# A change to a kernel

A Trainium2 kernel in raw Bass. Each change is traced through the code before it is run; then its result is given, and at the end why.

## The inputs

From the reference program:

~~~python
kernel_name = 'mk_conv_preact_d2_conv_nchw384_r4_29048f'
_drawn_inputs = setup_inputs
def setup_inputs(seed: int=0):
    np.random.seed(seed)
    _w = jnp.asarray
    def _rec_inputs():
        import jax
        import jax.numpy as jnp
        _gk = jax.random.key(seed)
        x = -0.0002221 + 1 * jax.random.normal(jax.random.fold_in(_gk, 1), (4, 96, 32, 32), jnp.float32)
        return x
    x = _rec_inputs()
    def _L0_conv_setup():
        import jax, jax.numpy as jnp
        import numpy as np
        NUM_HEADS = 8
        EPS = 1e-12
        def _l2norm(t):
            n = jnp.sqrt(jnp.sum(t * t, axis=-1, keepdims=True))
            return t / jnp.maximum(n, EPS)
        key = jax.random.key(seed)
        ks = jax.random.split(key, 4)
        c = 96
        x = jax.random.normal(ks[0], (4, c, 32, 32), dtype=jnp.float32)
        qkv_w = jax.random.normal(ks[1], (3 * c, c), dtype=jnp.float32) * (1.0 / np.sqrt(c))
        proj_w = jax.random.normal(ks[2], (c, c), dtype=jnp.float32) * (1.0 / np.sqrt(c))
        proj_b = jax.random.normal(ks[3], (c,), dtype=jnp.float32) * 0.01
        temperature = jnp.ones((NUM_HEADS, 1, 1), dtype=jnp.float32)
        return {'x': x, 'qkv_w': qkv_w, 'proj_w': proj_w, 'proj_b': proj_b, 'temperature': temperature}
    _L0_conv_all = _L0_conv_setup()
    _L0_conv_in = {k: v for k, v in _L0_conv_all.items() if k in ('qkv_w', 'proj_w', 'proj_b', 'temperature')}
    del _L0_conv_all
    def _L1_conv_setup():
        import jax, jax.numpy as jnp
        import numpy as np
        B, DIM, H, W = (2, 96, 64, 64)
        HID = DIM * 1
        P = 8
        key = jax.random.key(seed)
        k0, k1, k2, k3, k4 = jax.random.split(key, 5)
        x = jax.random.normal(k0, (B, DIM, H, W), jnp.float32)
        fft_filter = jax.random.normal(k1, (HID, P, P // 2 + 1), jnp.float32)
        w_in = jax.random.normal(k2, (HID, DIM), jnp.float32) * (1.0 / np.sqrt(DIM))
        w_dw = jax.random.normal(k3, (HID, 1, 3, 3), jnp.float32) * (1.0 / 3.0)
        w_out = jax.random.normal(k4, (DIM, HID // 2), jnp.float32) * (1.0 / np.sqrt(HID // 2))
        return {'x': x, 'fft_filter': fft_filter, 'w_in': w_in, 'w_dw': w_dw, 'w_out': w_out}
    _L1_conv_all = _L1_conv_setup()
    _L1_conv_in = {k: v for k, v in _L1_conv_all.items() if k in ('fft_filter', 'w_in', 'w_dw', 'w_out')}
    del _L1_conv_all
    return {'x': x, 'L0_conv_qkv_w': _L0_conv_in['qkv_w'], 'L0_conv_proj_w': _L0_conv_in['proj_w'], 'L0_conv_proj_b': _L0_conv_in['proj_b'], 'L0_conv_temperature': _L0_conv_in['temperature'], 'L1_conv_fft_filter': _L1_conv_in['fft_filter'], 'L1_conv_w_in': _L1_conv_in['w_in'], 'L1_conv_w_dw': _L1_conv_in['w_dw'], 'L1_conv_w_out': _L1_conv_in['w_out']}
def setup_inputs(seed=0):
    import zlib
    import numpy as np
    out = dict(_drawn_inputs(seed))
    spreads = {'L0_conv_temperature': (1.0, 0.6)}
    factors = {'L0_conv_proj_b': 6.22}
    for name, (base, spread) in spreads.items():
        noise = np.random.default_rng([zlib.crc32(name.encode()), seed]).standard_normal(out[name].shape)
        drawn = base * np.exp(spread * noise) if base else spread * noise
        out[name] = jnp.asarray(drawn.astype(out[name].dtype))
    for name, factor in factors.items():
        out[name] = (out[name] * factor).astype(out[name].dtype)
    return out
~~~

## The kernel

This version passes the check below. Parts that the changes do not touch are left out, as marked.

~~~python
import math
from contextlib import ExitStack
import numpy as np
import concourse.bass as bass
from concourse import mybir
ALU = mybir.AluOpType
ACT = mybir.ActivationFunctionType
AX = mybir.AxisListType
F32 = mybir.dt.float32
B, C, H, W = 4, 96, 32, 32
PIX = H * W
C1 = C + 1
HEADS = 8
HD = C // HEADS
GROUP = C // 32
EPS = 1e-5
L2_EPS = 1e-12
P = 8
FREQ = P * P
HALF = PIX // 2
STRIP = 128
STRIPS = HALF // STRIP
GATED = C // 2
# ... lines 24 to 31 stand in the diff
def frequencies():
    own = [(0, 0), (0, 4), (4, 0), (4, 4)]
    pairs = [(ky, kx) for kx in (1, 2, 3) for ky in range(P)] + [(ky, kx) for kx in (0, 4) for ky in (1, 2, 3)]
    return own, pairs
def basis():
    own, pairs = frequencies()
    y, x = np.meshgrid(np.arange(P), np.arange(P), indexing="ij")
    waves, back = [], []
    for ky, kx in own:
        waves.append(np.cos(2 * math.pi * (ky * y + kx * x) / P))
        back.append(1 / FREQ)
    for ky, kx in pairs:
        for wave in (np.cos, np.sin):
            waves.append(wave(2 * math.pi * (ky * y + kx * x) / P))
            back.append(2 / FREQ)
    return np.stack([w.ravel() for w in waves], 1), np.array(back)
# ... lines 48 to 52 left out
def filter_selection():
# ... lines 54 to 56 left out
    for f, (ky, kx) in enumerate(keys):
# ... lines 58 to 63 left out
K_MASK, K_BACK, K_SEL = 336, 432, 560
K_ALL = 688
W_QK, W_V, W_VT, W_PROJ, W_IN, W_IDENT, W_BIAS, W_TEMP = 0, 192, 288, 384, 480, 576, 672, 673
W_ALL = 674
L_FILTER, L_OUT, L_DW = 0, 96, 192
L_ALL = 192 + TAPS
def constants():
    waves, back = basis()
    out = np.zeros((128, K_ALL), np.float32)
    out[:LANES, K_IDENT:K_IDENT + LANES] = np.eye(LANES)
    out[:C, K_GROUP:K_GROUP + C] = np.kron(np.eye(C // GROUP), np.full((GROUP, GROUP), 1 / (GROUP * PIX)))
    out[:C, K_MASK:K_MASK + C] = MASKED * (1 - np.kron(np.eye(HEADS), np.ones((HD, HD))))
    out[:, K_DFT:K_DFT + 128] = both_patches(waves)
    out[:, K_BACK:K_BACK + 128] = both_patches((waves * back).T)
    out[:P * (P // 2 + 1), K_SEL:K_SEL + 128] = filter_selection()
    return out
# ... lines 80 to 122 stand in the diff
    with ExitStack() as ctx:
        def sb(name, shape):
            return ctx.enter_context(nc.sbuf_tensor(name, shape, F32))
        def sem(name):
            return ctx.enter_context(nc.semaphore(name))
        X = sb("X", [C, B, PIX])
        XT = sb("XT", [STRIP, B, 2 * STRIPS, C1])
        XF = sb("XF", [C1, B, PIX])
# ... lines 131 to 136 stand in the diff
        WTS = sb("WTS", [C1, W_ALL])
        LATE = sb("LATE", [128, L_ALL])
        FREAL = sb("FREAL", [2 * FREQ, C])
        DIAG = sb("DIAG", [LANES, max(PE_TAPS), LANES])
        ONES = sb("ONES", [C1, 1])
        POWER = sb("POWER", [C, 2])
        WARM = sb("WARM", [1, 2])
        ST = sb("ST", [C1, B, 12])
        NEGMEAN, NEGVAR, VAR, RSTD, SHIFT, BIAS, RQ, NMAX, SUM, RSUM, V2E, R2 = range(12)
        G = sb("G", [C1, B, C1 + 1])
        DUMP = sb("DUMP", [C, C])
        WA = sb("WA", [C1, B, 2 * C])
        U = sb("U", [C, B, 1])
        TK = sb("TK", [C1, B, C])
        QQ = sb("QQ", [C1, B, 2 * C])
        NRM = sb("NRM", [C, B, 2])
        RN = sb("RN", [C, B, 2])
        KL = sb("KL", [C, B, C])
        LM = sb("LM", [C, B, C])
        PR = sb("PR", [C, B, C])
        PJ = sb("PJ", [C, B, C])
        Q1 = sb("Q1", [C, B, C])
        M = sb("M", [C, B, C1])
        AT = sb("AT", [C1, B, C])
        AGA = sb("AGA", [C1, B, C])
        S2 = sb("S2", [C, B, 2])
        V2 = sb("V2", [C, B, 1])
        WI = sb("WI", [C1, B, C])
        BT = sb("BT", [C1, B, C])
        def col(b, which):
            return ST[0:C, b, which:which + 1]
        CH = [ctx.enter_context(nc.psum_tensor(f"CH{i}", [128, 512], F32)) for i in range(2)]
# ... lines 169 to 174 stand in the diff
        pool_set = sem("pool_set")
        diag_set, filter_sum, filter_set = sem("diag_set"), sem("filter_sum"), sem("filter_set")
# ... lines 177 to 198 stand in the diff
        @block.sync
        def _(sp):
            sp.dma_start(XT[:, 0], xT[0]).then_inc(xt_in[0], 16)
            for b in range(1, B):
                sp.dma_start(XT[:, b], xT[b]).then_inc(xt_in[b], 16)
            for b in range(B):
                sp.dma_start(X[:, b, :], x[b]).then_inc(x_in[b], 16)
            for step in ACT_ORDER:
                if step[0] == "final":
                    _, b, h = step
                    sp.wait_ge(a_free, through(A_STEPS, step))
                    sp.dma_start(out[b][:, HALF * h:HALF * (h + 1)],
                                 X[:, b, HALF * h:HALF * (h + 1)]).then_inc(stored, 16)
            sp.wait_ge(stored, 16 * 2 * B)
        @block.gpsimd
        def _(pool):
            nc.gpsimd.memset(POWER[:], -0.5).then_inc(pool_set, 1)
            nc.gpsimd.memset(ONES[:], 1.0).then_inc(pool_set, 1)
            pool.wait_ge(pool_set, 2)
            nc.gpsimd.memset(ST[C:C1, :, RSTD:RSTD + 1], 1.0).then_inc(pool_set, 1)
            pool.wait_ge(pool_set, 3)
            nc.gpsimd.memset(WI[C:C1, :, :], 0.0).then_inc(pool_set, 1)
            pool.wait_ge(pool_set, 4)
            nc.gpsimd.memset(Z[:, :, :, GATED:GELU_AT].rearrange("p b s z -> p (b s) z"),
                             0.0).then_inc(pool_set, 1)
            nc.gpsimd.memset(PAD[:, :, 0::H + 1, :], 0.0).then_inc(pool_set, 1)
# ... lines 225 to 241 stand in the diff
            act.dma_start(WTS[:], weights).then_inc(weights_in, 16)
            act.dma_start(CST[:, K_EARLY:K_ALL], consts[:, K_EARLY:K_ALL]).then_inc(late_in, 16)
            act.dma_start(LATE[:], late).then_inc(late_in, 16)
            act.wait_ge(pool_set, 1)
            nc.scalar.activation(WARM[:, 0:1], POWER[0:1, 0:1], ACT.Exp)
            n = 0
            for step in ACT_ORDER:
                b = step[1]
                if step[0] in ("spec", "back", "final"):
                    h = step[2]
# ... lines 252 to 254 left out
                    bias, func = 0.0, ACT.Copy
                    if step[0] == "spec":
                        dst, src = XF[:, b, HALF * h:HALF * (h + 1)], bank[0:C1, :]
                    elif step[0] == "back":
                        if b == 0 and h == 0:
                            act.wait_ge(pool_set, 7)
                        dst = PAD[:, b, 1 + ROWS * h:1 + ROWS * (h + 1), 1:1 + W]
                        src = bank[0:LANES, :].rearrange("c (y x) -> c y x", x=W)
                    else:
                        act.wait_ge(bias_set, b + 1)
                        dst, src = X[:, b, HALF * h:HALF * (h + 1)], bank[0:C, :]
                        bias, func = col(b, BIAS), ACT.Identity
                    nc.scalar.activation(dst, src, func, bias=bias).then_inc(a_free, 1)
                elif step[0] == "softmax":
# ... lines 269 to 277 stand in the diff
        def _(dve):
            done = [0]
            def then(ins):
                done[0] += 1
                ins.then_inc(v_done, 1)
                dve.wait_ge(v_done, done[0])
# ... lines 284 to 293 stand in the diff
                    else:
                        dve.wait_ge(diagonal_set, b)
                    v.scalar_tensor_tensor(DUMP[:], G[0:C, b, 0:C], 1.0, CST[0:C, K_IDENT:K_IDENT + C],
                                           ALU.mult, ALU.mult,
# ... lines 298 to 310 stand in the diff
                    v.tensor_scalar(WA[0:C, b, :], WTS[0:C, W_QK:W_QK + 2 * C], col(b, RSTD), None,
                                    ALU.mult).then_inc(scaled_set, 1)
# ... lines 313 to 319 stand in the diff
                    dve.wait_ge(late_in, 16 * 2)
                    for t in range(max(PE_TAPS)):
                        v.tensor_scalar(DIAG[:, t, :], CST[0:LANES, K_IDENT:K_IDENT + LANES], LATE[0:LANES, L_DW + t:L_DW + t + 1],
                                        None, ALU.mult).then_inc(diag_set, 1)
                elif name == "project":
                    dve.wait_ge(qk_sum, b + 1)
                    dve.wait_ge(scaled_set, b + 1)
                    dve.wait_ge(wa_set, b + 1)
                    v.tensor_copy(TK[:, b, :], ps[0:C1, C:2 * C]).then_inc(qk_set, 1)
                    v.tensor_tensor(QQ[:, b, :], WA[:, b, :], ps[0:C1, 0:2 * C], ALU.mult).then_inc(qk_set, 1)
                elif name == "logits":
                    dve.wait_ge(logit_sum, b + 1)
# ... lines 332 to 338 stand in the diff
                elif name == "softmax":
                    dve.wait_ge(turned_sum, b + 1)
                    dve.wait_ge(rq_set, b + 1)
                    if b == 0:
                        dve.wait_ge(late_in, 16 * 2)
                    then(v.scalar_tensor_tensor(LM[:, b, :], ps[0:C, 288:288 + C], col(b, RQ),
                                                CST[0:C, K_MASK:K_MASK + C], ALU.mult, ALU.add))
                    v.tensor_reduce(col(b, NMAX), LM[:, b, :], AX.X, ALU.max, negate=True).then_inc(logit_set, 1)
                elif name == "attend":
                    dve.wait_ge(exp_set, b + 1)
                    then(v.reciprocal(col(b, RSUM), col(b, SUM)))
                    v.tensor_scalar(PJ[:, b, :], WTS[0:C, W_PROJ:W_PROJ + C], col(b, RSUM), None, ALU.mult).then_inc(attn_set, 1)
                elif name == "q1":
                    dve.wait_ge(q1_sum, b + 1)
                    v.tensor_copy(Q1[:, b, :], ps[0:C, 0:C]).then_inc(q1_set, 1)
                elif name == "mix":
                    dve.wait_ge(m_sum, b + 1)
                    if b == 0:
                        dve.wait_ge(pool_set, 3)
                    v.scalar_tensor_tensor(AT[:, b, :], ps[0:C1, 192:192 + C], ST[:, b, RSTD:RSTD + 1],
                                           WTS[:, W_IDENT:W_IDENT + C], ALU.mult, ALU.add).then_inc(at_set, 1)
                    v.tensor_copy(M[:, b, 0:C], ps[0:C, 288:288 + C]).then_inc(m_set, 1)
                    v.tensor_tensor(col(b, BIAS), ps[0:C, 384:385], WTS[0:C, W_BIAS:W_BIAS + 1],
                                    ALU.add).then_inc(bias_set, 1)
                elif name == "second":
                    dve.wait_ge(ag_sum, b + 1)
                    dve.wait_ge(at_set, b + 1)
                    v.tensor_tensor(AGA[:, b, :], AT[:, b, :], ps[0:C1, 0:C], ALU.mult).then_inc(aga_set, 1)
                elif name == "square":
                    dve.wait_ge(square_sum, b + 1)
# ... lines 369 to 381 stand in the diff
                    dve.wait_ge(bt_sum, b + 1)
                    dve.wait_ge(wi_set, b + 1)
                    if b == 0:
                        dve.wait_ge(pool_set, 4)
                    v.scalar_tensor_tensor(BT[:, b, :], ps[0:C1, 96:96 + C], ST[:, b, RSTD:RSTD + 1],
                                           WI[:, b, :], ALU.mult, ALU.add).then_inc(bt_set, 1)
                elif name == "filter":
                    h, n = step[2], through(V_STEPS, step)
                    dve.wait_ge(v_full, n)
                    if b == 0 and h == 0:
                        dve.wait_ge(filter_set, 1)
                    zs = Z[:, b, STRIPS * h:STRIPS * (h + 1), :]
                    for first, at in ((0, 0), (GATED, GELU_AT)):
                        ins = v.tensor_tensor(
                            zs[:, :, at:at + GATED],
                            VB[(n - 1) % 2][:, 0:STRIPS * C].rearrange("p (s c) -> p s c", c=C)[
                                :, :, first:first + GATED],
                            FREAL[:, first:first + GATED].unsqueeze(1).broadcast_to([2 * FREQ, STRIPS, GATED]),
                            ALU.mult)
# ... lines 401 to 417 stand in the diff
                elif name == "gate":
                    h = step[2]
                    dve.wait_ge(gelu_set, through(GELU_STEPS, ("gelu", b, h)))
                    part = slice(HALF * h, HALF * (h + 1))
                    v.tensor_tensor(GT[:, b, part], GE[:, b, part], ACC[0:GATED, b, part],
                                    ALU.mult).then_inc(gate_set, 1)
        @block.tensor
        def _(pe):
            def mm(o, lhsT, rhs, start=True, stop=True):
                return nc.tensor.matmul(o, lhsT, rhs, start=start, stop=stop)
            ident = CST[0:C, K_IDENT:K_IDENT + C]
# ... lines 429 to 435 stand in the diff
                    if n > 2:
                        pe.wait_ge(a_free, n - 2)
                    if name == "spec":
                        pe.wait_ge(xt_in[b], 16)
                        if b == 0 and h == 0:
                            pe.wait_ge(early_in, 16)
                        for s in range(STRIPS):
                            ins = mm(bank[0:C1, STRIP * s:STRIP * (s + 1)], XT[:, b, STRIPS * h + s, :],
                                     CST[:, K_DFT:K_DFT + 128])
                    elif name == "back":
                        pe.wait_ge(v_free, through(V_STEPS, ("filter", b, h)))
                        if b == 0 and h == 0:
                            pe.wait_ge(pool_set, 5)
                        rows = bank[0:LANES, :].rearrange("c (y s x) -> c s y x", s=STRIPS, x=P)
                        for s in range(STRIPS):
                            ins = mm(rows[:, s], Z[:, b, STRIPS * h + s, :], CST[:, K_BACK:K_BACK + 128])
                    else:
# ... lines 453 to 469 stand in the diff
                    pe.wait_ge(gram_set, b + 1)
# ... lines 471 to 487 stand in the diff
                elif name == "project":
                    pe.wait_ge(scaled_set, b + 1)
                    pe.wait_ge(wa_set, b + 1)
                    pe.wait_ge(u_set, b + 1)
                    mm(ps[0:C1, 0:2 * C], G[:, b, 0:C1], WA[:, b, :]).then_inc(qk_sum, 1)
                elif name == "logits":
                    pe.wait_ge(qk_set, 2 * (b + 1))
                    if b == 0:
                        pe.wait_ge(pool_set, 2)
                    mm(ps[0:C, 384:385], QQ[:, b, 0:C], ONES[:])
                    mm(ps[0:C, 385:386], QQ[:, b, C:2 * C], ONES[:])
                    mm(ps[0:C, 192:192 + C], TK[:, b, :], WA[:, b, 0:C]).then_inc(logit_sum, 1)
                elif name == "softmax":
                    pe.wait_ge(kl_set, b + 1)
                    mm(ps[0:C, 288:288 + C], KL[:, b, :], ident).then_inc(turned_sum, 1)
                elif name == "attend":
                    pe.wait_ge(attn_set, b + 1)
                    mm(ps[0:C, 0:C], PR[:, b, :], PJ[:, b, :]).then_inc(q1_sum, 1)
                elif name == "mix":
                    pe.wait_ge(q1_set, b + 1)
                    mm(ps[0:C, 192:192 + C], WTS[0:C, W_V:W_V + C], Q1[:, b, :])
                    mm(ps[C:C1, 192:192 + C], U[:, b, :], Q1[:, b, :])
                    mm(ps[0:C, 288:288 + C], Q1[:, b, :], WTS[0:C, W_V:W_V + C])
                    mm(ps[0:C, 384:385], Q1[:, b, :], U[:, b, :]).then_inc(m_sum, 1)
                elif name == "second":
                    pe.wait_ge(at_set, b + 1)
                    pe.wait_ge(bias_set, b + 1)
                    mm(ps[0:C, 386:387], AT[:, b, :], G[:, b, C:C1])
                    mm(ps[0:C1, 0:C], G[:, b, 0:C1], AT[:, b, :]).then_inc(ag_sum, 1)
                elif name == "square":
                    pe.wait_ge(aga_set, b + 1)
# ... lines 519 to 525 stand in the diff
                    pe.wait_ge(wi_set, b + 1)
                    mm(ps[0:C1, 96:96 + C], M[:, b, :], WI[0:C, b, :]).then_inc(bt_sum, 1)
                elif name == "filter":
                    h, n = step[2], through(V_STEPS, step)
                    pe.wait_ge(bt_set, b + 1)
                    pe.wait_ge(a_free, through(A_STEPS, ("spec", b, h)))
                    pe.wait_ge(filter_set, 1)
                    if n > 2:
                        pe.wait_ge(v_free, n - 2)
                    for s in range(STRIPS):
                        at = HALF * h + STRIP * s
                        ins = mm(VB[(n - 1) % 2][:, C * s:C * (s + 1)], XF[:, b, at:at + STRIP], BT[:, b, :])
                    ins.then_inc(v_full, 1)
# ... lines 539 to 550 stand in the diff
                                 PAD[:, b, ROWS * h + dy:ROWS * (h + 1) + dy, dx:dx + W],
                                 start=(t == 0), stop=(t == PE_TAPS[b] - 1))
                    ins.then_inc(conv_sum, 1)
def kernel(**inputs):
    import concourse.bacc as bacc
    from concourse.bass_utils import run_bass_kernel_spmd
    f32 = np.float32
    qkv = np.asarray(inputs["L0_conv_qkv_w"])
    gates_first = np.r_[GATED:C, 0:GATED]
    x = np.asarray(inputs["x"]).reshape(B, C, 2, ROWS, STRIPS, P).transpose(0, 1, 2, 4, 3, 5)
    weights = np.zeros((C1, W_ALL), f32)
    weights[:C, W_QK:W_QK + 2 * C] = qkv[:2 * C].T
    weights[:C, W_V:W_V + C] = qkv[2 * C:]
    weights[:C, W_VT:W_VT + C] = qkv[2 * C:].T
# ... lines 565 to 573 left out
    late[:GATED, L_OUT:L_OUT + C] = np.asarray(inputs["L1_conv_w_out"]).T
    taps = np.asarray(inputs["L1_conv_w_dw"]).reshape(C, TAPS)
    late[:GATED, L_DW:L_DW + TAPS] = taps[GATED:]
    late[GELU_AT:LANES, L_DW:L_DW + TAPS] = taps[:GATED]
    xT = np.ones((B, STRIP, 2 * STRIPS, C1), f32)
    xT[..., :C] = x.reshape(B, C, 2 * STRIPS, STRIP).transpose(0, 3, 2, 1)
    arrays = {
        "x": x.reshape(B, C, PIX),
# ... lines 582 to 590 left out
    out = nc.dram_tensor("out", [B, C, PIX], F32, kind="ExternalOutput").ap()
# ... lines 592 to 594 left out
    return got.reshape(B, C, 2, STRIPS, ROWS, P).transpose(0, 1, 2, 4, 3, 5).reshape(B, C, H, W)
~~~

## The check

Each version is built for the chip and then run in the instruction-level simulator with its race detector on. The run must end, and the outputs must be finite and agree with the reference within bounds. A version can fail by a data race, a semaphore race, a deadlock, NaN or inf, wrong values, a read of memory that it has not written, or a refusal by the build. The simulator fills memory that was never written with NaN and refuses most reads of bytes that still belong to an earlier tile. The race detector takes semaphore waits and drains, with what follows from them, as order. Queue order serves between TensorE's matmuls and transposes, except in the row-tile case below; on another engine it does not order a compute instruction's write after an earlier compute instruction's read, whatever the distance. It also counts as data races, when nothing orders them, two engines on one PSUM bank and 32-partition quadrant, reads included; two matmuls from different row tiles of one tiling mode into one bank and quadrant; and two Pool instructions in which different Q7 cores both read or both write the same 16 partitions, the cores being counted from each operand's start partition. A wait on an engine's compute instruction covers its earlier compute instructions. Most reads of SBUF or PSUM bytes last written under another tensor's name are refused, padding included.

## Change 1, to the kernel above

~~~diff
--- before.py
+++ after.py
@@ -24,8 +24,10 @@
 GELU_AT = 64
 LANES = GELU_AT + GATED
 TAPS = 9
-PE_TAPS = (2, 2, 2, 3)
-PARTS = (1, 1, 1, 2)
+PE_TAPS = (0, 0, 1, 3)
+POOL_TAPS = (1, 1, 1, 0)
+POOL_GATES = 3
+PARTS = (2, 2, 2, 2)
 PW = W + 2
 ROWS = H // 2
 MASKED = -1e30
@@ -80,43 +82,55 @@
 def steps(text):
     return [(w.split(".")[0], *map(int, w.split(".")[1:])) for w in text.split()]
 PE_ORDER = steps("""
-    gram.0 spec.0.0 stats.0 gram.1 shift.0 spec.0.1 project.0 stats.1 spec.1.0 logits.0 gram.2 shift.1
-    softmax.0 setup.0 stats.2 gram.3 attend.0 project.1 spec.1.1 logits.1 mix.0 stats.3 spec.2.0
-    second.0 softmax.1 spec.2.1 square.0 spec.3.0 group.0 attend.1 spec.3.1 mix.1 fold.0 second.1
-    shift.2 square.1 filter.0.0 project.2 group.1 filter.0.1 logits.2 back.0.0 back.0.1 fold.1 softmax.2
-    shift.3 filter.1.0 project.3 attend.2 filter.1.1 logits.3 mix.2 conv.0.0 second.2 softmax.3 conv.0.1
-    square.2 attend.3 back.1.0 back.1.1 mix.3 group.2 conv.1.0 conv.1.1 second.3 fold.2 filter.2.0
-    filter.2.1 square.3 back.2.0 group.3 back.2.1 conv.2.0 conv.2.1 fold.3 filter.3.0 filter.3.1
-    back.3.0 back.3.1 conv.3.0 conv.3.1 final.0.0 final.0.1 final.1.0 final.1.1 final.2.0 final.2.1
-    final.3.0 final.3.1
+    gram.0 gram.1 gram.2 gram.3 stats.0 stats.1 stats.2 stats.3 setup.0 spec.0.0 spec.0.1 shift.0
+    shift.1 shift.2 project.0 shift.3 project.1 project.2 project.3 logits.0 logits.1 logits.2 logits.3
+    spec.1.0 softmax.0 softmax.1 spec.1.1 softmax.2 softmax.3 spec.2.0 attend.0 attend.1 attend.2
+    spec.2.1 mix.0 attend.3 mix.1 mix.2 mix.3 second.0 second.1 second.2 second.3 square.0 square.1
+    square.2 square.3 group.0 group.1 group.2 spec.3.0 group.3 spec.3.1 fold.0 fold.1 fold.2 filter.0.0
+    filter.0.1 filter.1.0 filter.1.1 filter.2.0 filter.2.1 back.0.0 back.0.1 back.1.0 back.1.1 fold.3
+    filter.3.0 filter.3.1 back.2.0 back.2.1 back.3.0 back.3.1 conv.2.0 conv.2.1 final.0.0 final.0.1
+    final.1.0 conv.3.0 final.1.1 conv.3.1 final.2.0 final.2.1 final.3.0 final.3.1
 """)
 ACT_ORDER = steps("""
-    spec.0.0 spec.0.1 spec.1.0 softmax.0 spec.1.1 spec.2.0 softmax.1 spec.2.1 spec.3.0 spec.3.1 back.0.0
-    back.0.1 softmax.2 softmax.3 back.1.0 back.1.1 back.2.0 gelu.0.0 back.2.1 gelu.0.1 back.3.0 back.3.1
-    gelu.1.0 gelu.1.1 final.0.0 final.0.1 gelu.2.0 gelu.2.1 final.1.0 final.1.1 final.2.0 gelu.3.0
-    final.2.1 final.3.0 gelu.3.1 final.3.1
+    spec.0.0 spec.0.1 spec.1.0 softmax.0 softmax.1 softmax.2 softmax.3 spec.1.1 spec.2.0 spec.2.1
+    spec.3.0 spec.3.1 back.0.0 back.0.1 tap.0.0.0 tap.0.8.0 tap.0.0.1 back.1.0 back.1.1 tap.0.8.1
+    back.2.0 back.2.1 tap.1.0.0 tap.1.8.0 tap.1.0.1 back.3.0 back.3.1 gelu.0.0 tap.1.8.1 tap.2.8.0
+    tap.2.8.1 final.0.0 gelu.0.1 final.0.1 gelu.1.0 final.1.0 gelu.1.1 final.1.1 gelu.2.0 final.2.0
+    gelu.2.1 gelu.3.0 final.2.1 gelu.3.1 final.3.0 final.3.1
 """)
 DVE_ORDER = steps("""
-    gram.0 var.0 norm.0 gram.1 shift.0 project.0 var.1 logits.0 norm.1 scale.0 gram.2 softmax.0 var.2
-    shift.1 attend.0 norm.2 setup.0 project.1 q1.0 gram.3 logits.1 mix.0 scale.1 var.3 second.0
-    softmax.1 norm.3 square.0 attend.1 group.0 q1.1 weigh.0 mix.1 fold.0 second.1 shift.2 square.1
-    filter.0.0 project.2 group.1 filter.0.1 logits.2 weigh.1 scale.2 fold.1 softmax.2 shift.3 attend.2
-    project.3 q1.2 filter.1.0 logits.3 filter.1.1 mix.2 scale.3 second.2 softmax.3 attend.3 tap.0.2.0
-    q1.3 square.2 tap.0.3.0 group.2 tap.0.4.0 mix.3 tap.0.5.0 weigh.2 tap.0.6.0 fold.2 second.3
-    tap.0.7.0 filter.2.0 filter.2.1 square.3 tap.0.8.0 tap.1.2.0 group.3 tap.1.3.0 weigh.3 tap.1.4.0
-    tap.1.5.0 fold.3 tap.1.6.0 filter.3.0 tap.1.7.0 filter.3.1 tap.1.8.0 tap.2.2.0 tap.2.3.0 tap.2.4.0
-    tap.2.5.0 gate.0.0 tap.2.6.0 gate.0.1 tap.2.7.0 gate.1.0 tap.2.8.0 tap.3.3.0 gate.1.1 tap.3.4.0
-    tap.3.5.0 gate.2.0 tap.3.6.0 gate.2.1 tap.3.7.0 tap.3.8.0 tap.3.3.1 tap.3.4.1 gate.3.0 tap.3.5.1
-    tap.3.6.1 tap.3.7.1 tap.3.8.1 gate.3.1
+    gram.0 gram.1 gram.2 gram.3 var.0 var.1 var.2 var.3 norm.0 norm.1 norm.2 norm.3 shift.0 shift.1
+    shift.2 project.0 shift.3 project.1 project.2 project.3 logits.0 logits.1 logits.2 logits.3 scale.0
+    scale.1 softmax.0 scale.2 scale.3 softmax.1 softmax.2 softmax.3 attend.0 attend.1 attend.2 attend.3
+    q1.0 q1.1 q1.2 setup.0 mix.0 q1.3 mix.1 mix.2 mix.3 second.0 second.1 second.2 second.3 square.0
+    square.1 square.2 square.3 group.0 group.1 group.2 group.3 weigh.0 weigh.1 weigh.2 fold.0 fold.1
+    fold.2 weigh.3 filter.0.0 filter.0.1 filter.1.0 filter.1.1 filter.2.0 filter.2.1 tap.0.1.0 fold.3
+    tap.0.2.0 tap.0.3.0 tap.0.4.0 tap.0.5.0 filter.3.0 filter.3.1 tap.0.6.0 tap.0.7.0 tap.0.1.1
+    tap.0.2.1 tap.0.3.1 tap.0.4.1 tap.0.5.1 tap.0.6.1 tap.0.7.1 tap.1.1.0 tap.1.2.0 tap.1.3.0 tap.1.4.0
+    tap.1.5.0 tap.1.6.0 tap.1.7.0 tap.1.1.1 tap.1.2.1 tap.1.3.1 tap.1.4.1 tap.1.5.1 tap.1.6.1 tap.1.7.1
+    tap.2.1.0 tap.2.2.0 tap.2.3.0 tap.2.4.0 tap.2.5.0 tap.2.6.0 tap.2.7.0 tap.2.1.1 tap.2.2.1 tap.2.3.1
+    tap.2.4.1 tap.2.5.1 tap.2.6.1 tap.2.7.1 tap.3.3.0 tap.3.4.0 tap.3.5.0 tap.3.6.0 tap.3.7.0 tap.3.8.0
+    tap.3.3.1 tap.3.4.1 tap.3.5.1 tap.3.6.1 tap.3.7.1 gate.3.0 tap.3.8.1 gate.3.1
+""")
+POOL_ORDER = steps("""
+    var.0 var.1 var.2 var.3 logits.0 logits.1 logits.2 logits.3 group.0 group.1 group.2 group.3
+    tap.0.8.0 gate.0.0 tap.0.8.1 gate.0.1 tap.1.8.0 gate.1.0 tap.1.8.1 gate.1.1 tap.2.8.0 gate.2.0
+    tap.2.8.1 gate.2.1
 """)
 A_STEPS = [s for s in PE_ORDER if s[0] in ("spec", "back", "final")]
 V_STEPS = [s for s in PE_ORDER if s[0] == "filter"]
 TAP_STEPS = [s for s in DVE_ORDER if s[0] == "tap"]
+ACT_TAP_STEPS = [s for s in ACT_ORDER if s[0] == "tap"]
 CONV_STEPS = [s for s in PE_ORDER if s[0] == "conv"]
 GELU_STEPS = [s for s in ACT_ORDER if s[0] == "gelu"]
 GATE_STEPS = [s for s in DVE_ORDER if s[0] == "gate"]
-def last_tap(b, h, t=TAPS - 1):
+def tap_step(b, h, t):
     return ("tap", b, t, h if PARTS[b] == 2 else 0)
+def tap_parts(b, part):
+    rows = H // PARTS[b]
+    return rows * part, rows
+def slot(b, t):
+    return sum(POOL_TAPS[:b]) + t - (TAPS - POOL_TAPS[b])
 def through(steps, step):
     return steps.index(step) + 1
 def build(nc, x, xT, consts, weights, late, out):
@@ -131,6 +145,7 @@
         Z = sb("Z", [STRIP, B, 2 * STRIPS, LANES])
         PAD = sb("PAD", [LANES, B, H + 2, PW])
         ACC = sb("ACC", [LANES, B, PIX])
+        SCALED = sb("SCALED", [LANES, max(sum(POOL_TAPS), 1), PIX])
         GE = sb("GE", [GATED, B, PIX])
         GT = sb("GT", [GATED, B, PIX])
         CST = sb("CST", [128, K_ALL])
@@ -169,6 +184,8 @@
         AB = [ctx.enter_context(nc.psum_tensor(f"AB{i}", [128, 512], F32)) for i in range(2)]
         VB = [ctx.enter_context(nc.psum_tensor(f"VB{i}", [128, 512], F32)) for i in range(2)]
         CV = ctx.enter_context(nc.psum_tensor("CV", [128, 2, 512], F32))
+        SMALL = [CH[0][:, :], CH[1][:, :], CV[:, 0, :], CV[:, 1, :]]
+        P_GRAM, P_GROUP, P_U = 400, 500, 388
         x_in = [sem(f"x_in{b}") for b in range(B)]
         xt_in = [sem(f"xt_in{b}") for b in range(B)]
         early_in, weights_in, late_in = sem("early_in"), sem("weights_in"), sem("late_in")
@@ -177,22 +194,23 @@
         v_done = sem("v_done")
         gram_sum, gram_set, diagonal_set = sem("gram_sum"), sem("gram_set"), sem("diagonal_set")
         group_mean, negmean_set = sem("group_mean"), sem("negmean_set")
-        var_set, rstd_set, shift_set = sem("var_set"), sem("rstd_set"), sem("shift_set")
+        var_set, shift_set = sem("var_set"), sem("shift_set")
         scaled_set, shift_sum, wa_set, u_set = sem("scaled_set"), sem("shift_sum"), sem("wa_set"), sem("u_set")
         qk_sum, qk_set, logit_sum = sem("qk_sum"), sem("qk_set"), sem("logit_sum")
-        norm_set, rnorm_set, logit_set = sem("norm_set"), sem("rnorm_set"), sem("logit_set")
+        norm_set, logit_set = sem("norm_set"), sem("logit_set")
         kl_set, turned_sum = sem("kl_set"), sem("turned_sum")
         rq_set = sem("rq_set")
         exp_set, attn_set = sem("exp_set"), sem("attn_set")
         q1_sum, q1_set, m_sum = sem("q1_sum"), sem("q1_set"), sem("m_sum")
         at_set, m_set, bias_set = sem("at_set"), sem("m_set"), sem("bias_set")
         ag_sum, aga_set, square_sum, s2_set = sem("ag_sum"), sem("aga_set"), sem("square_sum"), sem("s2_set")
-        group2_sum, var2_set, rstd2_set, wi_set = sem("group2_sum"), sem("var2_set"), sem("rstd2_set"), sem("wi_set")
+        group2_sum, var2_set, wi_set = sem("group2_sum"), sem("var2_set"), sem("wi_set")
         column_set = sem("column_set")
         bt_sum, bt_set = sem("bt_sum"), sem("bt_set")
         a_full, a_free = sem("a_full"), sem("a_free")
         v_full, v_free = sem("v_full"), sem("v_free")
-        conv_sum, tap_set = sem("conv_sum"), sem("tap_set")
+        conv_sum, act_tap_set = sem("conv_sum"), sem("act_tap_set")
+        tap_set, pool_done = sem("tap_set"), sem("pool_done")
         gelu_set, gate_set = sem("gelu_set"), sem("gate_set")
         stored = sem("stored")
         block = ctx.enter_context(nc.Block())
@@ -225,17 +243,34 @@
             nc.gpsimd.memset(PAD[:, :, 1:H + 1, 0::PW - 1], 0.0).then_inc(pool_set, 1)
             pool.wait_ge(pool_set, 2)
             nc.gpsimd.tensor_tensor(WARM[:, 1:2], ONES[0:1, 0:1], POWER[0:1, 0:1], ALU.pow)
-            for step in DVE_ORDER:
+            for n, step in enumerate(POOL_ORDER):
                 b = step[1]
+                if n:
+                    pool.wait_ge(pool_done, n)
+                else:
+                    pool.wait_ge(pool_set, 7)
                 if step[0] == "var":
                     pool.wait_ge(var_set, b + 1)
-                    nc.gpsimd.tensor_tensor(col(b, RSTD), col(b, VAR), POWER[:, 0:1], ALU.pow).then_inc(rstd_set, 1)
+                    ins = nc.gpsimd.tensor_tensor(col(b, RSTD), col(b, VAR), POWER[:, 0:1], ALU.pow)
                 elif step[0] == "logits":
                     pool.wait_ge(norm_set, b + 1)
-                    nc.gpsimd.tensor_tensor(RN[:, b, :], NRM[:, b, :], POWER[:], ALU.pow).then_inc(rnorm_set, 1)
+                    ins = nc.gpsimd.tensor_tensor(RN[:, b, :], NRM[:, b, :], POWER[:], ALU.pow)
                 elif step[0] == "group":
                     pool.wait_ge(var2_set, b + 1)
-                    nc.gpsimd.tensor_tensor(col(b, R2), col(b, V2E), POWER[:, 0:1], ALU.pow).then_inc(rstd2_set, 1)
+                    ins = nc.gpsimd.tensor_tensor(col(b, R2), col(b, V2E), POWER[:, 0:1], ALU.pow)
+                elif step[0] == "tap":
+                    t, part = step[2:]
+                    if t == TAPS - POOL_TAPS[b]:
+                        pool.wait_ge(tap_set, through(TAP_STEPS, ("tap", b, t - 1, part)))
+                    pool.wait_ge(act_tap_set, through(ACT_TAP_STEPS, step))
+                    y, rows = tap_parts(b, part)
+                    at = slice(W * y, W * (y + rows))
+                    ins = nc.gpsimd.tensor_tensor(ACC[:, b, at], ACC[:, b, at], SCALED[:, slot(b, t), at], ALU.add)
+                elif step[0] == "gate":
+                    pool.wait_ge(gelu_set, through(GELU_STEPS, ("gelu", b, step[2])))
+                    at = slice(HALF * step[2], HALF * (step[2] + 1))
+                    ins = nc.gpsimd.tensor_tensor(GT[:, b, at], GE[:, b, at], ACC[0:GATED, b, at], ALU.mult)
+                ins.then_inc(pool_done, 1)
         @block.scalar
         def _(act):
             act.dma_start(CST[:, 0:K_EARLY], consts[:, 0:K_EARLY]).then_inc(early_in, 16)
@@ -269,9 +304,24 @@
                     act.wait_ge(logit_set, b + 1)
                     nc.scalar.activation(PR[:, b, :], LM[:, b, :], ACT.Exp, bias=col(b, NMAX),
                                          accum_out=col(b, SUM)).then_inc(exp_set, 1)
+                elif step[0] == "tap":
+                    act.wait_ge(a_free, through(A_STEPS, ("back", b, 1)))
+                    if b == 0:
+                        act.wait_ge(late_in, 16 * 2)
+                    t, part = step[2:]
+                    y, rows = tap_parts(b, part)
+                    dy, dx = divmod(t, 3)
+                    to = SCALED[:, slot(b, t), :] if t else ACC[:, b, :]
+                    nc.scalar.activation(to[:, W * y:W * (y + rows)].rearrange("c (y x) -> c y x", x=W),
+                                         PAD[:, b, y + dy:y + dy + rows, dx:dx + W], ACT.Copy,
+                                         scale=LATE[0:LANES, L_DW + t:L_DW + t + 1]).then_inc(act_tap_set, 1)
                 elif step[0] == "gelu":
                     h = step[2]
-                    act.wait_ge(tap_set, through(TAP_STEPS, last_tap(b, h)))
+                    last = tap_step(b, h, TAPS - 1)
+                    if POOL_TAPS[b]:
+                        act.wait_ge(pool_done, through(POOL_ORDER, last))
+                    else:
+                        act.wait_ge(tap_set, through(TAP_STEPS, last))
                     part = slice(HALF * h, HALF * (h + 1))
                     nc.scalar.activation(GE[:, b, part], ACC[GELU_AT:LANES, b, part], ACT.Gelu).then_inc(gelu_set, 1)
         @block.vector
@@ -284,10 +334,10 @@
             v = nc.vector
             for step in DVE_ORDER:
                 name, b = step[0], step[1]
-                ps = CH[b % 2]
+                ps = SMALL[b]
                 if name == "gram":
                     dve.wait_ge(gram_sum, b + 1)
-                    v.tensor_copy(G[:, b, 0:C1], CV[0:C1, 0, 0:C1]).then_inc(gram_set, 1)
+                    v.tensor_copy(G[:, b, 0:C1], ps[0:C1, P_GRAM:P_GRAM + C1]).then_inc(gram_set, 1)
                     dve.wait_ge(gram_set, b + 1)
                     if b == 0:
                         dve.wait_ge(early_in, 16)
@@ -298,13 +348,13 @@
                                            accum_out=G[0:C, b, C1:C1 + 1]).then_inc(diagonal_set, 1)
                 elif name == "var":
                     dve.wait_ge(group_mean, b + 1)
-                    mean, square = CV[0:C, 1, 2 * b:2 * b + 1], CV[0:C, 1, 2 * b + 1:2 * b + 2]
+                    mean, square = ps[0:C, P_GROUP:P_GROUP + 1], ps[0:C, P_GROUP + 1:P_GROUP + 2]
                     then(v.tensor_scalar(col(b, NEGVAR), mean, mean, square, ALU.mult, ALU.subtract))
                     v.tensor_scalar(col(b, VAR), col(b, NEGVAR), -1.0, EPS, ALU.mult, ALU.add).then_inc(var_set, 1)
                     v.tensor_scalar(col(b, NEGMEAN), mean, -1.0, None, ALU.mult).then_inc(negmean_set, 1)
                 elif name == "norm":
                     dve.wait_ge(negmean_set, b + 1)
-                    dve.wait_ge(rstd_set, b + 1)
+                    dve.wait_ge(pool_done, through(POOL_ORDER, ("var", b)))
                     v.tensor_tensor(col(b, SHIFT), col(b, NEGMEAN), col(b, RSTD), ALU.mult).then_inc(shift_set, 1)
                     if b == 0:
                         dve.wait_ge(weights_in, 16)
@@ -313,7 +363,7 @@
                 elif name == "shift":
                     dve.wait_ge(shift_sum, b + 1)
                     v.tensor_copy(WA[C:C1, b, :], ps[C:C1, 192:192 + 2 * C]).then_inc(wa_set, 1)
-                    v.tensor_copy(U[:, b, :], ps[0:C, 400:401]).then_inc(u_set, 1)
+                    v.tensor_copy(U[:, b, :], ps[0:C, P_U:P_U + 1]).then_inc(u_set, 1)
                 elif name == "setup":
                     dve.wait_ge(filter_sum, 1)
                     v.tensor_copy(FREAL[:], VB[0][:, 0:C]).then_inc(filter_set, 1)
@@ -332,7 +382,7 @@
                     v.tensor_scalar(NRM[:, b, :], ps[0:C, 384:386], L2_EPS * L2_EPS, None,
                                     ALU.max).then_inc(norm_set, 1)
                 elif name == "scale":
-                    dve.wait_ge(rnorm_set, b + 1)
+                    dve.wait_ge(pool_done, through(POOL_ORDER, ("logits", b)))
                     v.tensor_scalar(KL[:, b, :], ps[0:C, 192:192 + C], RN[:, b, 1:2], None,
                                     ALU.mult).then_inc(kl_set, 1)
                     v.tensor_tensor(col(b, RQ), RN[:, b, 0:1], WTS[0:C, W_TEMP:W_TEMP + 1], ALU.mult).then_inc(rq_set, 1)
@@ -369,13 +419,13 @@
                     v.tensor_copy(S2[:, b, :], ps[0:C, 386:388]).then_inc(s2_set, 1)
                 elif name == "group":
                     dve.wait_ge(group2_sum, b + 1)
-                    mean, square = ps[0:C, 480:481], ps[0:C, 481:482]
+                    mean, square = ps[0:C, P_GROUP:P_GROUP + 1], ps[0:C, P_GROUP + 1:P_GROUP + 2]
                     then(v.tensor_scalar(V2[:, b, :], mean, mean, square, ALU.mult, ALU.subtract))
                     v.tensor_scalar(col(b, V2E), V2[:, b, :], -1.0, EPS, ALU.mult, ALU.add).then_inc(var2_set, 1)
                     dve.wait_ge(bias_set, b + 1)
                     v.tensor_scalar(M[:, b, C:C1], mean, -1.0, col(b, BIAS), ALU.mult, ALU.add).then_inc(column_set, 1)
                 elif name == "weigh":
-                    dve.wait_ge(rstd2_set, b + 1)
+                    dve.wait_ge(pool_done, through(POOL_ORDER, ("group", b)))
                     v.tensor_scalar(WI[0:C, b, :], WTS[0:C, W_IN:W_IN + C], col(b, R2), None,
                                     ALU.mult).then_inc(wi_set, 1)
                 elif name == "fold":
@@ -401,17 +451,18 @@
                     ins.then_inc(v_free, 1)
                 elif name == "tap":
                     t, part = step[2:]
-                    rows = H // PARTS[b]
-                    y = rows * part
+                    y, rows = tap_parts(b, part)
                     acc = ACC[:, b, W * y:W * (y + rows)].rearrange("c (y x) -> c y x", x=W)
-                    if t == PE_TAPS[b]:
+                    before = acc
+                    if t > max(PE_TAPS[b], 1):
+                        dve.wait_ge(tap_set, through(TAP_STEPS, ("tap", b, t - 1, part)))
+                    elif PE_TAPS[b]:
                         dve.wait_ge(conv_sum, through(CONV_STEPS, ("conv", b, part if PARTS[b] == 2 else 1)))
                         before = (CV[0:LANES, part, :] if PARTS[b] == 2 else
                                   CV[0:LANES, :, :].rearrange("c h n -> c (h n)")).rearrange(
                                       "c (y x) -> c y x", x=W)
                     else:
-                        dve.wait_ge(tap_set, through(TAP_STEPS, ("tap", b, t - 1, part)))
-                        before = acc
+                        dve.wait_ge(act_tap_set, through(ACT_TAP_STEPS, ("tap", b, 0, part)))
                     dy, dx = divmod(t, 3)
                     v.scalar_tensor_tensor(acc, PAD[:, b, y + dy:y + dy + rows, dx:dx + W], LATE[0:LANES, L_DW + t:L_DW + t + 1],
                                            before, ALU.mult, ALU.add).then_inc(tap_set, 1)
@@ -429,7 +480,7 @@
             group = CST[0:C, K_GROUP:K_GROUP + C]
             for step in PE_ORDER:
                 name, b = step[0], step[1]
-                ps = CH[b % 2]
+                ps = SMALL[b]
                 if name in ("spec", "back", "final"):
                     h, n = step[2], through(A_STEPS, step)
                     bank = AB[(n - 1) % 2]
@@ -453,17 +504,18 @@
                         pe.wait_ge(x_in[b], 16)
                         pe.wait_ge(at_set, b + 1)
                         mm(bank[0:C, :], AT[0:C, b, :], X[:, b, HALF * h:HALF * (h + 1)], stop=False)
-                        pe.wait_ge(gate_set, through(GATE_STEPS, ("gate", b, h)))
+                        if b < POOL_GATES:
+                            pe.wait_ge(pool_done, through(POOL_ORDER, ("gate", b, h)))
+                        else:
+                            pe.wait_ge(gate_set, through(GATE_STEPS, ("gate", b, h)))
                         ins = mm(bank[0:C, :], LATE[0:GATED, L_OUT:L_OUT + C],
                                  GT[:, b, :].rearrange("p (h y s x) -> p h s y x", h=2, y=ROWS, x=P)[:, h],
                                  start=False)
                     ins.then_inc(a_full, 1)
                 elif name == "gram":
                     pe.wait_ge(xt_in[b], 16)
-                    if b:
-                        pe.wait_ge(gram_set, b)
                     for s in range(2 * STRIPS):
-                        ins = mm(CV[0:C1, 0, 0:C1], XT[:, b, s, :], XT[:, b, s, :], start=(s == 0),
+                        ins = mm(ps[0:C1, P_GRAM:P_GRAM + C1], XT[:, b, s, :], XT[:, b, s, :], start=(s == 0),
                                  stop=(s == 2 * STRIPS - 1))
                     ins.then_inc(gram_sum, 1)
                 elif name == "stats":
@@ -471,17 +523,14 @@
                     pe.wait_ge(diagonal_set, b + 1)
                     if b == 0:
                         pe.wait_ge(early_in, 16)
-                    else:
-                        pe.wait_ge(negmean_set, b)
-                    mm(CV[0:C, 1, 2 * b:2 * b + 2], group, G[0:C, b, C:C1 + 1]).then_inc(group_mean, 1)
+                    mm(ps[0:C, P_GROUP:P_GROUP + 2], group, G[0:C, b, C:C1 + 1]).then_inc(group_mean, 1)
                 elif name == "shift":
                     pe.wait_ge(shift_set, b + 1)
+                    pe.wait_ge(negmean_set, b + 1)
                     if b == 0:
                         pe.wait_ge(weights_in, 16)
-                    if b >= 2:
-                        pe.wait_ge(bt_set, b - 1)
                     mm(ps[C:C1, 192:192 + 2 * C], col(b, SHIFT), WTS[0:C, W_QK:W_QK + 2 * C])
-                    mm(ps[0:C, 400:401], WTS[0:C, W_VT:W_VT + C], col(b, SHIFT)).then_inc(shift_sum, 1)
+                    mm(ps[0:C, P_U:P_U + 1], WTS[0:C, W_VT:W_VT + C], col(b, SHIFT)).then_inc(shift_sum, 1)
                 elif name == "setup":
                     pe.wait_ge(late_in, 16 * 2)
                     mm(VB[0][:, 0:C], CST[0:P * (P // 2 + 1), K_SEL:K_SEL + 128], LATE[0:P * (P // 2 + 1), L_FILTER:L_FILTER + C]).then_inc(filter_sum, 1)
@@ -519,7 +568,7 @@
                     mm(ps[0:C, 387:388], AGA[:, b, :], ONES[:]).then_inc(square_sum, 1)
                 elif name == "group":
                     pe.wait_ge(s2_set, b + 1)
-                    mm(ps[0:C, 480:482], group, S2[:, b, :]).then_inc(group2_sum, 1)
+                    mm(ps[0:C, P_GROUP:P_GROUP + 2], group, S2[:, b, :]).then_inc(group2_sum, 1)
                 elif name == "fold":
                     pe.wait_ge(m_set, b + 1)
                     pe.wait_ge(column_set, b + 1)
@@ -539,12 +588,13 @@
                 elif name == "conv":
                     h = step[2]
                     pe.wait_ge(a_free, through(A_STEPS, ("back", b, 1)))
-                    if b == 0:
-                        pe.wait_ge(gram_set, B)
-                        pe.wait_ge(negmean_set, B)
+                    earlier = [i for i in range(b) if PE_TAPS[i]]
+                    if not earlier:
+                        pe.wait_ge(bt_set, B)
                         pe.wait_ge(diag_set, max(PE_TAPS))
                     else:
-                        pe.wait_ge(tap_set, through(TAP_STEPS, last_tap(b - 1, h, PE_TAPS[b - 1])))
+                        i = earlier[-1]
+                        pe.wait_ge(tap_set, through(TAP_STEPS, tap_step(i, h, PE_TAPS[i])))
                     for t in range(PE_TAPS[b]):
                         dy, dx = divmod(t, 3)
                         ins = mm(CV[0:LANES, h, :], DIAG[:, t, :],
~~~

### Trace

1. The diff, hunk by hunk.
- Constants: `PE_TAPS` becomes (0,0,1,3), `POOL_TAPS` is (1,1,1,0), `POOL_GATES` is 3, and every batch gets two `PARTS`.
- Orders: PE, ACT and DVE are reordered, `POOL_ORDER` and `ACT_TAP_STEPS` are new, and helpers `tap_step`, `tap_parts` and `slot` appear.
- Memory: `SCALED` [112, 3, 1024] is added. `SMALL[b]` gives batch b one bank (CH0, CH1, CV0, CV1), with columns `P_GRAM` 400, `P_GROUP` 500 and `P_U` 388.
- Semaphores: `rstd_set`, `rnorm_set` and `rstd2_set` go; `act_tap_set` and `pool_done` come.
- Pool: chained by `pool_done`; gains tap adds and gates.
- ACT: gains scaled taps; the `gelu` wait changes.
- DVE: `gram`, `var`, `norm`, `shift`, `scale`, `group`, `weigh` and `tap` change.
- PE: `ps`, `gram`, `stats`, `shift`, `group`, `final` and `conv` change; several waits are removed.

2. Space. Large tensors per partition: X 16384, XT 12416, XF 16384, Z 14336, PAD 18496, ACC 16384, SCALED 12288, GE and GT 32768, which makes 139456 bytes. The rest adds about 33 KB, near 173 KB in all, well under the roughly 208 KiB usable. PSUM still has 2+2+2+2 = 8 banks.

3. Columns in one bank of `SMALL[b]`. `gram` takes 400:497, `stats` and `group` 500:502, `shift` 192:384 and 388, `project` 0:192. `logits` takes 192:288 and 384:386, `softmax` 288:384, `attend` 0:96. `mix` takes 192:384 and 384, `second` 0:96 and 386, `square` 387, `fold` 96:192. All lie below 512. Does a `start=True` harm an open accumulation? The Trainium skill's PSUM page says it clears written bits across the bank and the written quadrants, leaving the data. The only multi-matmul groups here are `gram` (eight matmuls in a row) and `conv` (consecutive in its bank), so no group is cut.

4. Bank conflicts between PE and DVE, for one b, now that waits are gone.
- `stats` waits `gram_set` and `diagonal_set`, after the DVE copy.
- `var` reads `mean` last for NEGMEAN; `shift` has the added `pe.wait_ge(negmean_set, b + 1)`.
- `project` waits `wa_set` and `u_set`; `logits` waits `qk_set` 2(b+1).
- `softmax` waits `kl_set`, after the last printed read of the logits. Lines just before NRM are left out in the diff's unchanged code.
- `attend` waits `attn_set`, which follows the `then` on LM.
- `mix` waits `q1_set`; `second` waits `bias_set`, the last read of `mix`; `square` waits `aga_set`; `group` waits `s2_set`.
- `fold` waits `column_set`, whose instruction is the last reader of `mean`.
Other batches sit in other banks, so the old `bt_set, b - 1`, `gram_set, b` and `negmean_set, b` waits guarded sharing that no longer exists.

5. Does `conv` collide with batches 2 and 3, whose small work lives in CV? The first convs are conv.2.0 and conv.2.1. `earlier` is [] because `PE_TAPS[0]` and `PE_TAPS[1]` are 0, so both run `pe.wait_ge(bt_set, B)`; bt_set reaches 4 only after DVE fold.3, the last small read. conv.3.0 has `earlier` = [2] and waits for ("tap",2,1,0), the DVE instruction that reads CV half 0; conv.3.1 waits for the part 1 twin. Each later read waits `conv_sum` 1, 2, 3 or 4. `diag_set` 3 is met by three DIAG writes. Row tiles: the new CV matmuls have K of 96, 97 or 112 from row 0, so no second row tile arises.

6. Tap arithmetic. b=0: ACT tap 0 writes `ACC`, DVE does 1 to 7, ACT scales 8, Pool adds it. At t=1, `1 > max(0,1)` is false and `PE_TAPS[0]` is 0, so DVE waits for ACT tap.0.0.part (values 1 and 3). At t=2 it waits on tap.0.1.part. b=2: t=1 takes CV after conv tap 0, then 2 to 7, then Pool 8. b=3: conv 0 to 2, DVE 3 to 8. Every tap occurs once per half. `slot(b,8)` = b, so slots 0, 1, 2 fit three.

7. ACT taps read PAD. Part 0 reaches rows 0 to 17, into the second half's rows; `act.wait_ge(a_free, through(A_STEPS, ("back", b, 1)))` gives 10, 12 and 14, covering both `back` writes. The borders are covered by ACT's earlier `pool_set, 7`. DVE inherits this through `act_tap_set` or, for conv batches, through PE's `a_free` wait. LATE is waited with 32. The operand `scale=LATE[0:LANES, ...]` is a per-partition pointer, which the ScalarE page allows; Copy with a pointer scale and the default bias is a form not used previously. Does Copy lose the scale? The tables page says Copy gets its own operand handling but gives no refusal, and the engine's formula is func(scale*in+bias). A small doubt remains.

8. Pool. pool_set counts POWER, ONES, ST, WI, Z, PAD, PAD = 7, so the first step's wait is reachable. Each later step waits `pool_done, n`, so a gate reads an ACC add that has completed on all cores. Tap adds wait `tap_set` of t=7 and the ACT tap; 8 equals `TAPS - POOL_TAPS[b]` for every Pool tap. Operands all start at partition 0, so Q7 cores agree. The unsignalled WARM op before them also starts at 0. Nothing reads PSUM. DVE waits become var b+1, logits 4+b+1, group 8+b+1, matching `POOL_ORDER`.

9. Deadlock, early part. PE runs shift.0, 1, 2, project.0, shift.3 and DVE uses the same order. spec.1.0 needs a_free 1, spec.2.1 needs a_free 4, which ACT gives after softmax.3; that needs PE softmax.3, issued earlier. DVE q1.0 to q1.2 need attend.0 to 2, then setup.0 and mix.0 are already fed. DVE tap.0.1.0 stands ahead of fold.3 and needs ACT tap.0.0.0, which needs back.0.1; PE issues that before fold.3, and its filters need only bt_set up to 3. No cycle.

10. Deadlock, late part. final.0.0 needs gate.0.0 on Pool, then gelu.0.0, then tap.0.8.0, then DVE tap.0.7.0; ACT reaches gelu.0.0 after back.3.1, which PE issued before any final. gelu.0.1 precedes ACT final.0.1, and gelu.1.0 precedes final.1.0. conv.3.0 sits after PE final.1.0 and needs only tap.2.1.0, fed by conv.2.0. ACT final.1.1 needs that conv.3.0, with no ACT work behind it required. DVE gate.3.0 waits gelu.3.0, which needs tap.3.8.0, earlier on DVE; gelu.3.1 needs tap.3.8.1, issued after gate.3.0. It closes.

11. A-bank pairing. PE, ACT and SP all take spec, back and final in batch order, so the 24 counts agree. `final` waits `pool_done` for b 0 to 2 and `gate_set` 1 and 2 for batch 3, matching who writes GT. The final in-place write of X follows `a_full`, and its store follows `a_free`.

12. Remaining: ACC lanes 48 to 63 pass through ACT and Pool. PAD lanes come from `back` over Z columns set by memset; LATE's setup for those lanes is left out, but the earlier DVE taps read those lanes too. Semaphores each have one incrementing engine and increase in that engine's order.

13. Weighing: no ordering gap or cycle was found. The riskiest new access is conv.2 overwriting the CV banks that held batches 2 and 3's small products; `pe.wait_ge(bt_set, B)` closes it. The residual risk is Copy with a pointer scale. The forecast is a pass.

Verdict before the run: it passes the check (chance of passing: 88 in 100).

### Result

The version passed the check.

## Why change 1 passed

A near version deadlocked:

~~~text
DeadlockException: Deadlock detected!
simulate(): machine quiescent with 5 timeline(s) still parked — deadlock:
  Core 0: SP is stuck at I-87 (UnconditionalBranch, just after kernel.py:189): stored (Sem163) is 0 and must be >= 128. Nothing found on this core adds to it.
  Core 0: DVE is stuck at I-97 (EventSemaphore): barrier_Pool_Activation_PE_DVE_SP_release (Sem97) is 0 and must be >= 1. PL I-102 (EventSemaphore) would add 4, but comes 1 instruction after I-101, where PL is stuck.
[cut]
~~~

From that version to this one (the hunks that bear on the fault; 11 others are left out):

~~~diff
--- before.py
+++ after.py
@@ -82,8 +82,40 @@
 def steps(text):
     return [(w.split(".")[0], *map(int, w.split(".")[1:])) for w in text.split()]
-PE_ORDER = steps("")
-ACT_ORDER = steps("")
-DVE_ORDER = steps("")
-POOL_ORDER = steps("")
+PE_ORDER = steps("""
+    gram.0 gram.1 gram.2 gram.3 stats.0 stats.1 stats.2 stats.3 setup.0 spec.0.0 spec.0.1 shift.0
+    shift.1 shift.2 project.0 shift.3 project.1 project.2 project.3 logits.0 logits.1 logits.2 logits.3
+    spec.1.0 softmax.0 softmax.1 spec.1.1 softmax.2 softmax.3 spec.2.0 attend.0 attend.1 attend.2
+    spec.2.1 mix.0 attend.3 mix.1 mix.2 mix.3 second.0 second.1 second.2 second.3 square.0 square.1
+    square.2 square.3 group.0 group.1 group.2 spec.3.0 group.3 spec.3.1 fold.0 fold.1 fold.2 filter.0.0
+    filter.0.1 filter.1.0 filter.1.1 filter.2.0 filter.2.1 back.0.0 back.0.1 back.1.0 back.1.1 fold.3
+    filter.3.0 filter.3.1 back.2.0 back.2.1 back.3.0 back.3.1 conv.2.0 conv.2.1 final.0.0 final.0.1
+    final.1.0 conv.3.0 final.1.1 conv.3.1 final.2.0 final.2.1 final.3.0 final.3.1
+""")
+ACT_ORDER = steps("""
+    spec.0.0 spec.0.1 spec.1.0 softmax.0 softmax.1 softmax.2 softmax.3 spec.1.1 spec.2.0 spec.2.1
+    spec.3.0 spec.3.1 back.0.0 back.0.1 tap.0.0.0 tap.0.8.0 tap.0.0.1 back.1.0 back.1.1 tap.0.8.1
+    back.2.0 back.2.1 tap.1.0.0 tap.1.8.0 tap.1.0.1 back.3.0 back.3.1 gelu.0.0 tap.1.8.1 tap.2.8.0
+    tap.2.8.1 final.0.0 gelu.0.1 final.0.1 gelu.1.0 final.1.0 gelu.1.1 final.1.1 gelu.2.0 final.2.0
+    gelu.2.1 gelu.3.0 final.2.1 gelu.3.1 final.3.0 final.3.1
+""")
+DVE_ORDER = steps("""
+    gram.0 gram.1 gram.2 gram.3 var.0 var.1 var.2 var.3 norm.0 norm.1 norm.2 norm.3 shift.0 shift.1
+    shift.2 project.0 shift.3 project.1 project.2 project.3 logits.0 logits.1 logits.2 logits.3 scale.0
+    scale.1 softmax.0 scale.2 scale.3 softmax.1 softmax.2 softmax.3 attend.0 attend.1 attend.2 attend.3
+    q1.0 q1.1 q1.2 setup.0 mix.0 q1.3 mix.1 mix.2 mix.3 second.0 second.1 second.2 second.3 square.0
+    square.1 square.2 square.3 group.0 group.1 group.2 group.3 weigh.0 weigh.1 weigh.2 fold.0 fold.1
+    fold.2 weigh.3 filter.0.0 filter.0.1 filter.1.0 filter.1.1 filter.2.0 filter.2.1 tap.0.1.0 fold.3
+    tap.0.2.0 tap.0.3.0 tap.0.4.0 tap.0.5.0 filter.3.0 filter.3.1 tap.0.6.0 tap.0.7.0 tap.0.1.1
+    tap.0.2.1 tap.0.3.1 tap.0.4.1 tap.0.5.1 tap.0.6.1 tap.0.7.1 tap.1.1.0 tap.1.2.0 tap.1.3.0 tap.1.4.0
+    tap.1.5.0 tap.1.6.0 tap.1.7.0 tap.1.1.1 tap.1.2.1 tap.1.3.1 tap.1.4.1 tap.1.5.1 tap.1.6.1 tap.1.7.1
+    tap.2.1.0 tap.2.2.0 tap.2.3.0 tap.2.4.0 tap.2.5.0 tap.2.6.0 tap.2.7.0 tap.2.1.1 tap.2.2.1 tap.2.3.1
+    tap.2.4.1 tap.2.5.1 tap.2.6.1 tap.2.7.1 tap.3.3.0 tap.3.4.0 tap.3.5.0 tap.3.6.0 tap.3.7.0 tap.3.8.0
+    tap.3.3.1 tap.3.4.1 tap.3.5.1 tap.3.6.1 tap.3.7.1 gate.3.0 tap.3.8.1 gate.3.1
+""")
+POOL_ORDER = steps("""
+    var.0 var.1 var.2 var.3 logits.0 logits.1 logits.2 logits.3 group.0 group.1 group.2 group.3
+    tap.0.8.0 gate.0.0 tap.0.8.1 gate.0.1 tap.1.8.0 gate.1.0 tap.1.8.1 gate.1.1 tap.2.8.0 gate.2.0
+    tap.2.8.1 gate.2.1
+""")
 A_STEPS = [s for s in PE_ORDER if s[0] in ("spec", "back", "final")]
 V_STEPS = [s for s in PE_ORDER if s[0] == "filter"]
~~~

The easiest place to break is the sharing of CV. Batches 2 and 3 now keep their small products in `CV[:, 0, :]` and `CV[:, 1, :]`, and conv.2.0 and conv.2.1 later overwrite those banks. `PE_TAPS` begins 0, 0, so `earlier` is empty for b = 2 and both convs run `pe.wait_ge(bt_set, B)`. That count reaches 4 only at DVE fold.3, whose `scalar_tensor_tensor` is the last small-product read. conv.3.h waits for ("tap",2,1,h), the DVE read of that CV half. The rule against two engines in one bank and quadrant stands in the check's description and on the PSUM page.

The near run does not test that wait. There all four orders are `steps("")`, so the step loops issue nothing. SP issues no store, yet still runs `sp.wait_ge(stored, 16 * 2 * B)`, which is 128. The message says `stored (Sem163) is 0 and must be >= 128` and `Nothing found on this core adds to it`. In this version the filled `ACT_ORDER` holds eight "final" steps, each storing with 16, so 128 is reached. DVE's stuck barrier comes likely from the same stop; what Pool waits for at I-101 is cut. A version with filled orders but without the `bt_set` wait: not run.

On a chip. No chip run of this version is shown, and a pass in the simulator leaves that open.

The trace in hindsight. The forecast was right. Step 5 decided it, with the order walk of steps 9 and 10.
- Step 4, "Lines just before NRM are left out": they are printed; line 332, where the diff's hunk opens with NRM, directly follows `dve.wait_ge(logit_sum, b + 1)`.
- Step 5, "K of 96, 97 or 112": gram.2 and gram.3 also write CV, contracting 128 partitions.
- Step 9, "need only bt_set up to 3": filters also wait on `a_free`, `filter_set` and, for n > 2, `v_free`.
- Step 10, "needs only tap.2.1.0": conv.3.0 also waits `a_free` 16, for back.3.1.
- Step 11, "PE, ACT and SP all take spec, back and final": SP acts on finals alone.
- Step 12, "increase in that engine's order": `late_in` and `stored` count DMA completions, which have no such order; the waits take the full 32 and 128.

The pass settles, for the simulator, step 7's doubt about Copy with a pointer scale. Steps 11 and 12 touched left-out lines: ACT's wait on `a_full` and the set-up of `late` are not printed.

To carry over. When PSUM banks take on a second use and the engine orders are rewritten, check that the first overwrite waits for the last read of every earlier tenant, and that the filled orders produce every count the final wait expects.
